# A change to a kernel

A Trainium2 kernel in raw Bass. Each change is traced through the code before it is run; then its result is given, and at the end why.

## The inputs

From the reference program:

~~~python
kernel_name = 'mk_conv_attn_hybrid_d4_conv_nhwc128_d0c0c3'
~~~

The reference program's inputs, by name, type and shape:

~~~text
x: float32 [4, 64, 64, 128]
L0_conv_w_in: float32 [128, 512]
L0_conv_conv_w: float32 [3, 3, 1, 256]
L0_conv_conv_b: float32 [256]
L0_conv_w_xproj: float32 [256, 40]
L0_conv_w_dt: float32 [8, 256]
L0_conv_b_dt: float32 [256]
L0_conv_A_log: float32 [256, 16]
L0_conv_D_param: float32 [256]
L0_conv_ln_w: float32 [256]
L0_conv_ln_b: float32 [256]
L0_conv_w_out: float32 [256, 128]
L1_conv_W_in: float32 [512, 128]
L1_conv_conv_w: float32 [256, 1, 3, 3]
L1_conv_conv_b: float32 [256]
L1_conv_x_proj_w: float32 [4, 40, 256]
L1_conv_dt_proj_w: float32 [4, 256, 8]
L1_conv_dt_proj_b: float32 [4, 256]
L1_conv_A_logs: float32 [1024, 16]
L1_conv_Ds: float32 [1024]
L1_conv_ln_w: float32 [256]
L1_conv_ln_b: float32 [256]
L1_conv_W_out: float32 [128, 256]
L2_attn_W1: float32 [256, 16]
L2_attn_b1: float32 [16]
L2_attn_w2: float32 [16, 1]
L2_attn_b2: float32 [1]
L2_ffn_gate_w: float32 [64, 128]
L2_ffn_gate_b: float32 [64]
L2_ffn_weight1: float32 [64, 129, 512]
L2_ffn_weight2: float32 [64, 513, 128]
L3_attn_Wq: float32 [128, 128]
L3_attn_bq: float32 [128]
L3_attn_Wk: float32 [128, 128]
L3_attn_bk: float32 [128]
L3_attn_Wv: float32 [128, 128]
L3_attn_bv: float32 [128]
L3_ffn_gate_w: float32 [64, 128]
L3_ffn_gate_b: float32 [64]
L3_ffn_weight1: float32 [64, 129, 512]
L3_ffn_weight2: float32 [64, 513, 128]
~~~

## The kernel

This version passes the check below. Parts that the changes do not touch are left out, as marked.

~~~python
import math
from contextlib import ExitStack
import concourse.bass as bass
from concourse import mybir
ALU = mybir.AluOpType
ACT = mybir.ActivationFunctionType
F32 = mybir.dt.float32
BF16 = mybir.dt.bfloat16
P = 128
L = 4096
W = 64
DI = 256
NS = 16
R = 8
T = 512
NCH = L // T
# ... lines 17 to 25 stand in the diff
NQ = NS // 2
NGR = DI // HP
A16, I8 = 16, 8
# ... lines 29 to 33 left out
Y0, B0, M0 = 0, 2, 6
def program(nc, t, res, cdram, out, batches):
    ctx = ExitStack()
    def sb(name, shape, dt=F32):
        return ctx.enter_context(nc.sbuf_tensor(name, shape, dt))
    with ctx:
        ps = ctx.enter_context(nc.psum_tensor("ps", [P, 8, T], F32))
        counting = []
        def sem(name, credit=True):
            s = ctx.enter_context(nc.semaphore(name))
            if credit:
                counting.append(s)
            return s
        ds = bass.ds
        ident = sb("ident", [P, P])
        pair = sb("pair", [P, HP])
        anti = sb("anti", [P, HP])
# ... lines 51 to 54 left out
        eps = sb("eps", [P, 2])
        lay = []
        for n, kk in ((0, 1), (1, K)):
# ... lines 58 to 64 stand in the diff
        xT = sb("xT", [P, L])
        V = sb("V", [P, 2, L])
        ypad = sb("ypad", [P, 2, PW * PW])
# ... lines 68 to 75 stand in the diff
            starts[name] = total
            total += words
        def region(name, words, skipped=0):
            return arena[:, starts[name] + skipped:starts[name] + skipped + words]
        def whole(name):
            return region(name, sizes[name])
        D = whole("D").rearrange("p (n j t) -> p n j t", n=NS, j=4)
        wide = whole("wide").rearrange("p (a g t) -> p a g t", a=2, g=NGR)
        square = whole("Cs").rearrange("p (a h t) -> p a h t", a=2, h=2)
# ... lines 85 to 92 stand in the diff
        cr = whole("cr")
        BTs = whole("BTs").rearrange("p (a x) -> p a x", a=2)
        carry = whole("carry").rearrange("p (k x) -> p k x", k=K)
        f_bias = region("du", L // I8)
# ... lines 97 to 103 stand in the diff
        w1f, w1g = sb("w1f", [P, P]), sb("w1g", [P, P])
        b1c, w2c, b2c = sb("b1c", [P, 1]), sb("w2c", [P, 1]), sb("b2c", [P, 1])
        own = sb("own", [P, I8])
        w2pick = sb("w2pick", [P, 4, 32])
        before = sb("before", [P, T + 3 * P], BF16)
# ... lines 109 to 111 left out
        tanh = [region("D", PASS, i * PASS) for i in range(8)]
        scores = whole("duT")
        scoresT = region("G", 4 * T)
        att = region("a", P)
        sel = region("a", 2 * T, T).rearrange("p (n t) -> p n t", t=T)
        Gf = whole("G")
        used = [0]
        def in_g(*shape):
            n = math.prod(shape)
            v = Gf[:, used[0]:used[0] + n]
            used[0] += n
            return v if len(shape) == 1 else v.rearrange("p (a b) -> p a b", a=shape[0])
        moe = [dict(gw=in_g(E64), gb=in_g(1), b1=in_g(4, E64), b2=in_g(P)) for _ in range(2)]
# ... lines 125 to 128 left out
        s_w = sem("weights_loaded", False)
        s_const = sem("constants_made", False)
        s_aexp = sem("decay_rates_made", False)
        bar = sem("stage_ended", False)
# ... lines 133 to 138 stand in the diff
            scan_sems.append(s)
            return s
        xp_done, cr_done = scan_sem("xproj_done"), scan_sem("c_b_ranks_copied")
        bt_ps, bt_done, c_sent = scan_sem("b_turned_psum"), scan_sem("b_turned"), scan_sem("c_in_dram")
        dt_done, ar_done = scan_sem("dt_done"), scan_sem("abs_relu_done")
# ... lines 144 to 149 left out
        g_done, ysum_done, evac = scan_sem("g_done"), scan_sem("ysum_done"), scan_sem("y_kept")
        carried = scan_sem("carry_saved")
        c_ready = [scan_sem(f"c_loaded{x}") for x in range(NCS)]
# ... lines 153 to 158 left out
        k_mu, k_yc, k_sq, k_var, k_rs = sem("mu_done"), sem("centred"), sem("squared"), sem("var_done"), sem("rstd")
        k_yn, k_yl, k_yg, k_op, k_res = sem("normed"), sem("affine"), sem("gated"), sem("out_proj"), sem("residual")
        l_mu, l_c, l_sq, l_var, l_rs, l_n = (sem("ln_mean"), sem("ln_centred"), sem("ln_squared"), sem("ln_var"),
# ... lines 162 to 185 left out
        def settled(e):
            e.sem_inc(waits_taken, 1)
# ... lines 188 to 192 left out
        def turned(v):
            return v[:, :, ::-1] if len(v.shape) == 3 else v[:, ::-1]
        def image(k, c):
            if k % 2 == 0:
                a = c * T if k == 0 else (NCH - 1) * T - c * T
                return Y[:, :, a:a + T].rearrange("p s (a b) -> p s a b", a=ROWS)
            a = c * ROWS if k == 1 else W - ROWS - c * ROWS
            return Y.rearrange("p s (h w) -> p s w h", w=W)[:, :, a:a + ROWS, :]
        def order(ly, k, c, h):
            if k % 2 == 0:
                return V[:, h, c * T:c * T + T]
            if ly == 0:
                return V[:, h, :].rearrange("p (h w) -> p w h", w=W)[:, c * ROWS:c * ROWS + ROWS, :]
            return V[:, h, :].rearrange("p (a g h w) -> p g a w h", a=4, g=4, h=16)[:, c // 2, 2 * (c % 2):2 * (c % 2) + 2]
        class Step:
            def __init__(s, ly, it):
# ... lines 209 to 211 left out
                s.opens = it % K == 0 if ly == 0 else True
                s.back = s.k >= 2
                s.turn_b = ly == 1 and s.back
                s.nat = NCH - 1 - s.c if s.back else s.c
                s.last = s.c == NCH - 1
                s.kw = s.k if ly == 1 else 0
        def plan(ly):
            return [Step(ly, it) for it in range(ITS)]
        def coming(its, st, ahead):
            nx = its[st.it + ahead] if st.it + ahead < ITS else None
            return nx if nx and nx.opens else None
        def built(ly, its, st, n):
            if n >= 2:
                nx = its[st.it + 1] if st.it + 1 < ITS else None
                return (nx, n - 2) if nx and nx.opens else None
            return (st, n + NS - 2) if st.it and st.opens else None
        def by_pool(ly, p, n):
            return n % 2 == 1 if p == 0 else ly == 1 and n in (0, 1, 9, 13, 14, 15)
# ... lines 230 to 237 stand in the diff
            x = B0 + 2 * (i % 2)
            return ps[:, x:x + 2, :].rearrange("p a t -> p (a t)").rearrange("p (t u) -> p u t", u=2)
        class Pe:
            def __init__(s, e):
                s.e = e
            def xproj(s, ly, st, used):
                e, w = s.e, lay[ly]
                if used:
                    e.wait_ge(dut_done, used)
# ... lines 247 to 270 stand in the diff
                e.wait_ge(delta_done, prepped)
                for j in range(4):
                    for h in range(2):
                        m = e.transpose(ps[:, M0 + j // 2, (j % 2) * 2 * P + h * P:(j % 2) * 2 * P + h * P + P],
                                        du[:, h, j * P:j * P + P], ident[:, :])
                m.then_inc(dut_ps, 1)
            def inputs(s, ly, st, n):
# ... lines 278 to 288 left out
                for j in range(4):
                    for u in range(2):
                        g = 2 * h + u
                        for r in range(2):
                            at = 2 * HP * 2 * (1 - r) + HP * (3 - j) if st.turn_b else 2 * HP * 2 * r + HP * j
                            for x in range(2):
# ... lines 295 to 306 stand in the diff
                    for h in range(2):
                        y = ps[:, Y0 + h, :]
                        v = order(1, k, c, h)
                        if len(v.shape) == 4:
                            y = y.rearrange("p (a b c) -> p a b c", a=2, b=16)
                        e.matmul(y, skip[:, k, h, :], v, start=False, stop=False)
            def ysum(s, ly, st, n):
                e, i = s.e, st.it * NS + n
# ... lines 315 to 325 stand in the diff
                                 start=(q == 0), stop=(q == NQ - 1))
                m.then_inc(ysum_done, 1)
            def run(s, ly):
# ... lines 329 to 332 left out
                s.turn_du(its[0], 1)
                s.inputs(ly, its[0], 0)
# ... lines 335 to 340 stand in the diff
                    for n in range(NS):
                        if n + 1 < NS:
                            s.inputs(ly, st, n + 1)
                        elif nx:
# ... lines 345 to 362 stand in the diff
            def copy_rows(s, st):
                e, p = s.e, st.p
# ... lines 365 to 371 stand in the diff
                e.activation(BTs[:, p % 2, :], ps[:, M0, 0:4 * NS], ACT.Copy).then_inc(bt_done, 1)
            def diagonal(s, ly, st, n):
# ... lines 374 to 377 left out
                for x in range(4):
                    i = e.activation(D[:, n, x, :], anti[:, :] if st.turn_b else pair[:, :], ACT.Copy,
                                     scale=BTs[:, p % 2, NS * x + n:NS * x + n + 1])
                i.then_inc(d_act, 1)
# ... lines 382 to 388 stand in the diff
                    e.wait_ge(rep_done, 64 * (p - 1))
                e.activation(tmp[:, h, :], ps[:, M0 + h, :], ACT.Abs, bias=bias)
                e.activation(delta[:, p % 2, h, :], ps[:, M0 + h, :], ACT.Relu, bias=bias).then_inc(ar_done, 1)
            def exp(s, st):
                e, p = s.e, st.p
                e.wait_ge(ar_done, 2 * p + 2)
                e.activation(tmp[:, :, :], tmp[:, :, :], ACT.Exp, scale=-1.0).then_inc(ex_done, 1)
            def log(s, st):
# ... lines 397 to 399 left out
                e.activation(ps[:, M0:M0 + 2, :], tmp[:, :, :], ACT.Ln, bias=1.0)
            def square(s, st, turned_du):
# ... lines 402 to 404 left out
                e.activation(du[:, :, :], tmp[:, :, :], ACT.Square, scale=math.sqrt(0.5)).then_inc(lnsq_done, 1)
            def copy_du(s, st):
                e, it = s.e, st.it
                e.wait_ge(dut_ps, it + 1)
                if it >= 2:
# ... lines 410 to 421 stand in the diff
                    return
                e.wait_ge(scan_done, 2 * i + 2)
                x = 2 * (i % NHS)
                e.activation(carry[:, st.k, 2 * n:2 * n + 2], H[:, x:x + 2, T - 1], ACT.Copy).then_inc(carried, 1)
            def decays(s, ly, st, n):
# ... lines 427 to 430 left out
                for u in range(2):
                    j = it * TILES + 2 * n + u
                    if j >= NA:
                        e.wait_ge(scan_done, j - NA + 1)
                    g = 2 * h + u
                    d = wide[:, st.p % 2, g, :]
                    e.activation(decay[:, j % NA, :], turned(d) if st.turn_b else d, ACT.Exp,
                                 scale=w["na"][:, st.kw, g, q:q + 1]).then_inc(a_ready, 1)
            def run(s, ly):
# ... lines 440 to 457 left out
                for st in its:
                    nx = its[st.it + 1] if st.it + 1 < ITS else None
                    prep, late = coming(its, st, 2), coming(its, st, 1)
                    for n in range(NS):
                        if n + 2 < NS:
                            s.decays(ly, st, n + 2)
                        elif nx:
# ... lines 465 to 467 left out
                        elif ly == 0 and st.it:
                            s.keep_state(its[st.it - 1], NS - 1)
                        if late and n == 0:
                            s.abs_relu(ly, late, 1)
                        if late and n == 1:
                            s.copy_b(late)
                            s.exp(late)
                        if late and n == 2:
# ... lines 476 to 483 stand in the diff
                            s.copy_rows(prep)
                        if prep and n == 15:
                            s.abs_relu(ly, prep, 0)
# ... lines 487 to 494 stand in the diff
            def softplus_max(s, st):
                e, p = s.e, st.p
                e.wait_ge(w_done, p + 1)
                e.tensor_tensor(ps[:, M0:M0 + 2, :], ps[:, M0:M0 + 2, :], du[:, :, :], ALU.max).then_inc(mx_done, 1)
            def softplus_add(s, st):
                e, p = s.e, st.p
                e.wait_ge(mx_done, p + 1)
                e.tensor_tensor(delta[:, p % 2], ps[:, M0:M0 + 2, :], delta[:, p % 2], ALU.add).then_inc(delta_done, 1)
            def scan(s, ly, st, n, h):
# ... lines 504 to 508 left out
                if h == 0 and i >= NHS:
                    e.wait_ge(g_done, i - NHS + 1)
                    if s.saved(i - NHS):
                        e.wait_ge(carried, s.saved(i - NHS))
                first = zero[:, :]
                if st.c:
                    first = carry[:, st.k if ly == 0 else 0, 2 * n + h:2 * n + h + 1]
                e.tensor_tensor_scan(H[:, 2 * (i % NHS) + h, :], decay[:, j % NA, :], b_pair(i)[:, h, :], first,
                                     ALU.mult, ALU.add).then_inc(scan_done, 1)
# ... lines 518 to 520 left out
            def keep_state(s, ly, st, n):
                e, i = s.e, st.it * NS + n
                if st.last or ly == 0:
                    return
                e.wait_ge(scan_done, 2 * i + 2)
                x = 2 * (i % NHS)
                e.tensor_reduce(carry[:, 0, 2 * n:2 * n + 2], H[:, x:x + 2, T - 1:T],
                                axis=mybir.AxisListType.X, op=ALU.add).then_inc(carried, 1)
            def keep_y(s, st):
                e = s.e
                e.wait_ge(ysum_done, NS * (st.it + 1))
                y = ps[:, Y0:Y0 + 2, :]
                y = (turned(y) if st.back else y).rearrange("p s (a b) -> p s a b", a=ROWS)
                m = image(st.k, st.c)
                if st.k == 0:
                    e.tensor_copy(m, y).then_inc(evac, 1)
                else:
                    if st.it:
                        e.wait_ge(evac, st.it)
                    e.tensor_tensor(m, m, y, ALU.add).then_inc(evac, 1)
            def run(s, ly):
# ... lines 542 to 544 left out
                for st in its:
                    prep = coming(its, st, 1)
                    for n in range(NS):
                        s.scan(ly, st, n, 0)
                        if n:
# ... lines 550 to 564 stand in the diff
            def small(s, st):
                e, p = s.e, st.p
                e.wait_ge(lnsq_done, p + 1)
                e.tensor_tensor(du[:, :, :], tmp[:, :, :], du[:, :, :], ALU.subtract).then_inc(w_done, 1)
            def inputs(s, ly, st):
# ... lines 570 to 573 left out
                for h in range(2):
                    u = order(ly, st.k % 2, st.nat, h)
                    d = delta[:, st.p % 2, h, :]
                    o = blocks(du[:, h, :])
                    if len(u.shape) == 4:
# ... lines 579 to 589 left out
            def diagonal(s, ly, st, n):
# ... lines 591 to 594 left out
                src = BTs[:, p % 2, n::NS].rearrange("p (j o) -> p j o", o=1).to_broadcast([P, 4, HP])
                mask = (anti if st.turn_b else pair)[:, :].rearrange("p (o t) -> p o t", o=1).to_broadcast([P, 4, HP])
                e.tensor_tensor(D[:, n], mask, src, ALU.mult).then_inc(d_pool, 1)
            def weigh(s, st, n):
                e, i = s.e, st.it * NS + n
                g = i // 2
                if n % 2 == 0:
                    e.wait_ge(c_ready[g % NCS], 32 * (g // NCS + 1))
                e.wait_ge(scan_done, 2 * i + 2)
                if i >= NGS:
                    e.wait_ge(ysum_done, i - NGS + 1)
                c = Cs[:, g % NCS:g % NCS + 1, :]
                c = turned(c) if st.turn_b else c
                e.tensor_tensor(G[:, 2 * (i % NGS):2 * (i % NGS) + 2, :], H[:, 2 * (i % NHS):2 * (i % NHS) + 2, :],
                                c.to_broadcast([P, 2, T]), ALU.mult).then_inc(g_done, 1)
# ... lines 610 to 629 left out
        class Sync:
            def __init__(s, e):
                s.e = e
            def send_c(s, ly, st):
                e, p = s.e, st.p
                e.wait_ge(cr_done, p + 1)
                if p >= 3:
# ... lines 637 to 643 stand in the diff
                    e.wait_ge(c_sent, 32 * (st.p + 1))
                if g >= NCS:
                    e.wait_ge(g_done, 2 * (g - NCS) + 2)
                x = g % NCS
                for u in range(2):
                    e.dma_start(Cs[HP * u:HP * u + HP, x, :], cdram[st.p % 3][2 * q + u:2 * q + u + 1, :].partition_broadcast(HP)).then_inc(c_ready[x], 16)
            def spread(s, ly, st):
                e, p = s.e, st.p
                e.wait_ge(delta_done, p + 1)
                if p >= 2:
                    e.wait_ge(scan_done, TILES * (st.it - (K if ly == 0 else 1)))
                for x in range(2):
                    for u in range(2):
                        e.dma_start(wide[HP * x:HP * x + HP, p % 2, u::2, :], delta[HP * u:HP * u + HP, p % 2, :, :]).then_inc(rep_done, 16)
# ... lines 658 to 677 left out
        def dve_front(e, ly, q):
# ... lines 679 to 692 left out
            e.tensor_tensor(gn[:, 5:6], gn[:, 4:5], gn[:, 4:5], ALU.mult).then_inc(gn_s, 1)
# ... lines 694 to 696 left out
            e.scalar_tensor_tensor(gn[:, 7:8], gn[:, 2:3], -1.0, gn[:, 6:7], ALU.mult, ALU.mult).then_inc(gn_v, 1)
# ... lines 698 to 701 left out
            for c in range(NCH):
                if c >= 2:
                    e.wait_ge(pr_done, of(q, 2 * (c - 2) + 1, 2 * NCH))
                e.tensor_scalar(xn[:, c % 2, :], xT[:, c * T:c * T + T], gn[:, 6:7], gn[:, 7:8],
                                ALU.mult, ALU.add).then_inc(xn_done, 1)
            for p in range(CP):
# ... lines 708 to 711 left out
                dst = acc[:, p % 2, :].rearrange("p (a b) -> p a b", a=16)
                for tap in range(9):
                    src = padv[:, 1, 16 * p + tap // 3:16 * p + tap // 3 + 16, tap % 3:tap % 3 + W]
                    if tap == 0:
                        e.tensor_scalar(dst, src, w["cw"][:, 1, 0:1], w["cb"][:, 1:2], ALU.mult, ALU.add).then_inc(cvd_done, 1)
                    else:
                        e.wait_ge(cvd_done, of(q, 9 * p + tap - 1, 9 * CP))
                        e.scalar_tensor_tensor(dst, src, w["cw"][:, 1, tap:tap + 1], dst, ALU.mult, ALU.add).then_inc(cvd_done, 1)
            if ly == 0:
                for n, h in enumerate((1, 0)):
# ... lines 722 to 726 left out
                    e.tensor_scalar(Y[:, h, :], V[:, h, :], dall[:, h:h + 1], None, ALU.mult).then_inc(yi_done, 1)
# ... lines 728 to 756 left out
        def act_front(e, ly, q):
            w = lay[ly]
            e.wait_ge(gn_v, of(q, 2, 4))
            e.activation(gn[:, 6:7], gn[:, 4:5], ACT.Ln, bias=eps[:, 0:1]).then_inc(gn_a, 1)
            e.wait_ge(gn_a, of(q, 0, 2))
            e.activation(gn[:, 6:7], gn[:, 6:7], ACT.Exp, scale=-0.5).then_inc(gn_a, 1)
            e.wait_ge(border, of(q, 0, 1))
            for c in range(NCH):
                for h in range(2):
                    e.wait_ge(pr_done, of(q, 2 * c + h, 2 * NCH))
                    e.activation(padv[:, h, 1 + ROWS * c:1 + ROWS * c + ROWS, 1:1 + W],
                                 ps[:, 2 + 2 * (c % 2) + h, :].rearrange("p (a b) -> p a b", a=ROWS),
                                 ACT.Copy).then_inc(pad_done, 1)
            def silu(dst_h, row, rows, src, bias):
                if ly == 0:
                    e.activation(V[:, dst_h, row * W:(row + rows) * W], src, ACT.Silu, bias=bias).then_inc(silu_done, 1)
                else:
                    hg, wh = row // 16, row % 16
                    v = V[:, dst_h, hg * 1024:hg * 1024 + 1024].rearrange("p (g a b) -> p a g b", g=4, a=16)
                    e.activation(v[:, wh:wh + rows], src.rearrange("p (a g b) -> p a g b", a=rows, g=4),
                                 ACT.Silu, bias=bias).then_inc(silu_done, 1)
            for h, c in turns:
                if h == 0:
                    e.wait_ge(cv_done, of(q, c, NCH))
                    silu(0, ROWS * c, ROWS, ps[:, 6 + c % 2, :], w["cb"][:, 0:1])
                else:
                    e.wait_ge(cvd_done, of(q, 9 * c + 8, 9 * CP))
                    silu(1, 16 * c, 16, acc[:, c % 2, :], 0.0)
        def dve_back(e, ly, q):
# ... lines 786 to 791 stand in the diff
            def centre(c):
                e.wait_ge(k_mu, of(q, c, NCH))
                if c >= 2:
                    e.wait_ge(k_yn, of(q, 2 * (c - 2) + 1, 2 * NCH))
                for h in range(2):
                    e.tensor_tensor(yc[:, c % 2, h, :], Y[:, h, c * T:c * T + T], ps[:, c % 2, :], ALU.subtract).then_inc(k_yc, 1)
            def norm(c):
                e.wait_ge(k_rs, of(q, 2 * c + 1, 2 * NCH))
# ... lines 800 to 806 stand in the diff
                e.tensor_tensor(yn[:, c % 2], yn[:, c % 2], V[:, :, c * T:c * T + T], ALU.mult).then_inc(k_yg, 1)
            def add(c):
                e.wait_ge(k_op, of(q, c, NCH))
                e.tensor_tensor(xT[:, c * T:c * T + T], xT[:, c * T:c * T + T], ps[:, 4 + c % 2, :], ALU.add).then_inc(k_res, 1)
# ... lines 811 to 819 left out
        def pe_back(e, ly, q):
# ... lines 821 to 836 left out
            def var(c):
                e.wait_ge(k_sq, of(q, c, NCH))
                if c >= 2:
                    e.wait_ge(k_rs, of(q, 2 * (c - 2), 2 * NCH))
# ... lines 841 to 857 left out
        def act_back(e, ly, q):
# ... lines 859 to 863 left out
            settled(e)
            e.preload_act_table_set("natural_log_exp_and_others")
            def squared(c):
# ... lines 867 to 869 left out
                e.activation(square[:, c % 2], delta[:, c % 2], ACT.Square).then_inc(k_sq, 1)
            def rstd(c):
# ... lines 872 to 880 stand in the diff
                    e.activation(normed[:, c % 2, h, :], normed[:, c % 2, h, :], ACT.Identity, scale=w["lw"][:, h:h + 1],
                                 bias=w["lb"][:, h:h + 1]).then_inc(k_yl, 1)
# ... lines 883 to 889 left out
        def ln_pe(e, q, src):
            def mu(c):
                if c >= 2:
                    e.wait_ge(l_c, of(q, c - 2, NCH))
                e.matmul(ps[:, c % 2, :], mean128[:, :].to_broadcast([P, P]), src(c), start=True, stop=True).then_inc(l_mu, 1)
            def var(c):
                e.wait_ge(l_sq, of(q, c, NCH))
                if c >= 2:
                    e.wait_ge(l_rs, of(q, 2 * (c - 2), 2 * NCH))
                e.matmul(ps[:, 2 + c % 2, :], mean128[:, :].to_broadcast([P, P]), tmp[:, c % 2, :], start=True, stop=True).then_inc(l_var, 1)
# ... lines 900 to 904 left out
        def ln_act(e, q, dst):
            for i in range(NCH + 1):
                if i < NCH:
# ... lines 908 to 910 left out
                    e.activation(tmp[:, i % 2, :], dst(i), ACT.Square).then_inc(l_sq, 1)
                if i >= 1:
                    c = i - 1
# ... lines 914 to 922 stand in the diff
                    e.wait_ge(l_mu, of(q, i, NCH))
                    e.tensor_tensor(dst(i), src(i), ps[:, i % 2, :], ALU.subtract).then_inc(l_c, 1)
# ... lines 925 to 931 stand in the diff
        passes = [(J, off, min(PASS, J * T - off)) for J in range(1, JB + 1) for off in range(0, J * T, PASS)]
        NP1 = [len([x for x in passes if x[0] == J]) for J in range(1, JB + 1)]
        TOT_P = 4 * sum(NP1)
        TOT_B = 4 * sum(J * 4 for J in range(1, JB + 1)) // 4
        def walk(e, b, run):
            np_, nb_ = 0, 0
            for J in range(1, JB + 1):
                mine = [x for x in passes if x[0] == J]
                settled(e)
# ... lines 941 to 966 left out
        def val(i, per=1, n=0):
            return i * per + (CR + n + 1)
        def pe_attn(e, b):
            ln_pe(e, b, cols(xT))
            for c in range(NCH):
                e.wait_ge(l_n, of(b, c, NCH))
# ... lines 973 to 978 left out
            e.wait_ge(l_rs, of(b, 2 * NCH - 1, 2 * NCH))
# ... lines 980 to 1024 left out
            def turn_out(blk):
                e.wait_ge(att_s, val(blk))
                e.transpose(ps[:, 7, 0:P], att, ident[:, :]).then_inc(at_ps, 1)
# ... lines 1028 to 1031 left out
        def act_attn(e, b):
            ln_act(e, b, cols(a_xn))
            for c in range(NCH):
                e.wait_ge(g_ps, of(b, c, NCH))
                e.activation(a_g[:, c * T:c * T + T], ps[:, 6 + c % 2, :], ACT.Identity, bias=b1c[:, :]).then_inc(g_rdy, 1)
            for c in range(NCH):
                e.wait_ge(tk_ps, of(b, c, NCH))
                e.activation(tok[:, 4 * c:4 * c + 4, 0:P], ps[:, c % 2, :].rearrange("p (a d) -> p a d", a=4),
                             ACT.Copy).then_inc(tk_rdy, 1)
# ... lines 1041 to 1044 left out
            def block_(J, r, blk, mine, prev):
# ... lines 1046 to 1049 left out
                for i, (off, N, p, bank) in enumerate(mine):
                    if i:
                        prev = (J, blk, mine[i - 1])
                    for u in range(4):
                        e.wait_ge(sc_mm, val(p, 4, u) - 2)
                        for c in range(4):
                            e.activation(tanh[(4 * u + c) % NT][:, 0:N], a_g[:, off:off + N], ACT.Tanh,
                                         bias=row_bias[:, 4 * c + u:4 * c + u + 1]).then_inc(th_done, 1)
                        if prev and u == 0:
                            exp(prev)
            def exp(prev):
# ... lines 1061 to 1063 left out
                e.activation(scores[:, 0:N], ps[:, 0:N // T, :].rearrange("p a t -> p (a t)"), ACT.Exp,
                             bias=b2c[:, :]).then_inc(e_done, 1)
# ... lines 1066 to 1107 left out
        B = batches
# ... lines 1109 to 1233 left out
        class ActTail:
            def norm(s, e, q, b):
                ln_act(e, q, cols(img(b)))
            def logits(s, e, f):
                for b in range(B):
                    for c in range(NCH):
# ... lines 1240 to 1242 left out
                        e.activation(logit[a:a + E64, b // 2, c * T:c * T + T], ps[a:a + E64, c % 2, :], ACT.Identity,
                                     bias=moe[f]["gb"][a:a + E64, :]).then_inc(lg_rdy, 1)
# ... lines 1245 to 1284 left out
            def attend(s, e, b):
# ... lines 1286 to 1290 left out
                for c in range(NCH):
# ... lines 1292 to 1294 left out
                    e.activation(tmp[:, c % 2, :], ps[:, c % 2, :], ACT.Identity, scale=kvs[:, NCH:NCH + 1],
                                 bias=kvs[:, NCH + 1:NCH + 2]).then_inc(q_out, 1)
        class DveTail:
# ... lines 1298 to 1318 left out
            def pool(s, e, f):
                e.memset(group_in[:, :, :, :], 0.0).then_inc(c_out, 1)
                for sb in range(32):
# ... lines 1322 to 1324 left out
                    e.tensor_copy(Cs[:, sb % 2, 0:P * B], ps[:, 4 + sb % 2, 0:P * B]).then_inc(c_tok, 1)
# ... lines 1326 to 1329 left out
            def experts(s, e, f):
                def step(h, o):
                    if h:
# ... lines 1333 to 1335 left out
                        e.tensor_copy(group_in[:, u, :, 0:B], pooled[:, 0:B, ds(EG * g, EG)].rearrange("p b e -> p e b")).then_inc(d_in, 1)
# ... lines 1337 to 1357 left out
            def attend(s, e, b):
# ... lines 1359 to 1367 left out
                e.tensor_tensor(kvs[:, NCH + 1:NCH + 2], kvs[:, NCH:NCH + 1], qkvb[:, 0:1], ALU.mult).then_inc(q_sum, 1)
                for c in range(NCH):
                    e.wait_ge(q_out, val(b * NCH + c))
                    x = cols(xT)(c)
                    e.tensor_tensor(x, x, tmp[:, c % 2, :], ALU.add).then_inc(q_add, 1)
# ... lines 1373 to 1380 left out
        class SyncTail(PoolTail):
            def experts(s, e, f):
                m = f + 2
                def load(g, u):
                    i = g + f * NGRP
                    e.wait_ge(d_h, val(i) - 2)
                    e.dma_start(slots[2 * u].rearrange("p (e h) -> p e h", e=EG),
                                t[f"u1_{m}"][ds(EG * g, EG), 0:P, :].rearrange("e d h -> d e h")).then_inc(d_w1[u], 16)
                    e.wait_ge(d_o, val(i) - 2)
                    e.dma_start(slots[2 * u + 1].rearrange("p (e h) -> p e h", e=EG),
                                t[f"u2_{m}"][ds(EG * g, EG), 0:HID, :].rearrange("e (p c) o -> p e (c o)", c=4)).then_inc(d_w2[u], 16)
# ... lines 1392 to 1394 left out
        def tail(e, x, load, store):
# ... lines 1396 to 1405 left out
            for f in range(2):
# ... lines 1407 to 1416 left out
                for b in range(B):
# ... lines 1418 to 1421 left out
                    if f == 0:
# ... lines 1423 to 1426 left out
                        store(res, b)
# ... lines 1428 to 1434 left out
        def _(e):
            n = 0
            for ly, w in enumerate(lay):
# ... lines 1438 to 1445 stand in the diff
            assert n == N_WEIGHTS
            with e.Fori(0, batches) as b:
                e.dma_start(xT[:], t["xT"][ds(b, 1)].rearrange("a p l -> (a p) l")).then_inc(s_x, 16)
                e.wait_ge(s_x, b * 16 + 16)
# ... lines 1450 to 1458 stand in the diff
                e.wait_ge(s_store, b * 16 + 16)
                settled(e)
                barrier(e, b * (NSTG + 2) + (NSTG + 1))
            loads = [B * 16]
            def load(what, b):
                if what == "weights":
                    for dst, name in ((wq, "wq"), (wk, "wk"), (wv, "wv"), (qkvb, "qkvb")):
                        e.dma_start(dst, t[name]).then_inc(s_w, 16)
                    for m, w in zip((2, 3), moe):
                        for name in ("gw", "gb", "b1", "b2"):
                            e.dma_start(w[name], t[f"{name}_{m}"]).then_inc(s_w, 16)
                    e.wait_ge(s_w, 16 * (N_WEIGHTS + 12))
                else:
                    e.dma_start(xT[:], res[b]).then_inc(s_x, 16)
# ... lines 1473 to 1475 left out
            def store(dst, b):
                e.dma_start(dst[b], xT[:]).then_inc(s_store, 16)
# ... lines 1478 to 1481 left out
        def _(e):
            e.memset(ident[:], 0.0).then_inc(s_const, 1)
# ... lines 1484 to 1488 left out
            e.memset(eps[:, 0:1], 1e-5).then_inc(s_const, 1)
            e.memset(eps[:, 1:2], 1e-10).then_inc(s_const, 1)
# ... lines 1491 to 1493 left out
            for s in counting:
                e.nop().then_inc(s, CR)
# ... lines 1496 to 1498 left out
            e.affine_select(out=anti[:], in_=anti[:], compare_op=ALU.not_equal, fill=1.0, base=1 - HP,
                            pattern=[[1, HP]], channel_multiplier=1).then_inc(s_const, 1)
# ... lines 1501 to 1508 left out
            e.affine_select(out=anti[:], in_=anti[:], compare_op=ALU.not_equal, fill=1.0, base=1 - P,
                            pattern=[[1, HP]], channel_multiplier=1).then_inc(s_const, 1)
# ... lines 1511 to 1528 left out
        def _(e):
            e.wait_ge(s_w, 16 * N_WEIGHTS)
            for ly, w in enumerate(lay):
                e.tensor_scalar(w["na"][:], w["na"][:], 85.0, None, ALU.min).then_inc(s_aexp, 1)
                kk = w["kk"]
# ... lines 1534 to 1542 left out
            for ly, w in enumerate(lay):
                e.tensor_scalar(w["na"][:], w["na"][:], -1.0, None, ALU.mult).then_inc(s_aexp, 1)
# ... lines 1545 to 1559 left out
        def _(e):
# ... lines 1561 to 1563 left out
            for ly, w in enumerate(lay):
                e.activation(w["na"][:], w["na"][:], ACT.Exp).then_inc(s_aexp, 1)
# ... lines 1566 to 1584 left out
        def _(e):
            e.wait_ge(s_w, 16 * N_WEIGHTS)
            x = Pe(e)
            with e.Fori(0, batches) as b:
# ... lines 1589 to 1595 left out
                    barrier(e, b * (NSTG + 2) + (3 + 3 * ly))
                pe_attn(e, b)
# ... lines 1598 to 1604 stand in the diff
    from concourse import mybir as _mybir
    from concourse.bass_utils import run_bass_kernel_spmd as _run
    i = {k: np.asarray(v) for k, v in inputs.items()}
    B = i["x"].shape[0]
    def halves(a):
        return a.reshape(a.shape[0], 2, P, -1).transpose(2, 0, 1, 3)
    def pairs(a):
        return a.reshape(a.shape[0], NGR, HP, NQ, 2).transpose(4, 2, 0, 1, 3).reshape(P, a.shape[0], NGR, NQ)
    def c_b_ranks(a):
        return np.concatenate([a[..., R + NS:], a[..., R:R + NS], a[..., :R]], axis=-1)
    a = {"xT": i["x"].reshape(B, L, P).transpose(0, 2, 1)}
    c0, c1 = "L0_conv_", "L1_conv_"
    a["win0"], a["win1"] = i[c0 + "w_in"], i[c1 + "W_in"].T
    a["cw0"] = halves(i[c0 + "conv_w"].reshape(1, 9, DI).transpose(0, 2, 1))[:, 0]
    a["cw1"] = halves(i[c1 + "conv_w"].reshape(1, DI, 9))[:, 0]
# ... lines 1620 to 1655 left out
    res = nc.dram_tensor("residual_dram", (B, P, L), _mybir.dt.float32, kind="Internal").ap()
# ... lines 1657 to 1660 left out
~~~

## The check

Each version is built for the chip and then run in the instruction-level simulator with its race detector on. The run must end, and the outputs must be finite and agree with the reference within bounds. A version can fail by a data race, a semaphore race, a deadlock, NaN or inf, wrong values, a read of memory that it has not written, or a refusal by the build. The simulator fills memory that was never written with NaN and refuses most reads of bytes that still belong to an earlier tile.

## Change 1, to the kernel above

~~~diff
--- before.py
+++ after.py
@@ -17,9 +17,10 @@
 TILES = 2 * NS
 K = 4
 ITS = K * NCH
-NA, NHS, NGS, NCS = 6, 3, 3, 4
+NA, NHS, NGS, NCS = 6, 4, 6, 4
 PW = W + 2
 CR = 64
+LAG = (2, 1, 1, 2, 2, 1, 1, 1, 1, 1, 2, 1, 2, 1, 2, 1)
 ROWS = T // W
 XR = 40
 HP = P // 2
@@ -58,7 +59,7 @@
             lay.append(dict(
                 kk=kk,
                 win=sb(f"win{n}", [P, 2 * DI]), cw=sb(f"cw{n}", [P, 2, 9]), cb=sb(f"cb{n}", [P, 2]),
-                wx=sb(f"wx{n}", [P, kk, 2, XR]), wdt=sb(f"wdt{n}", [XR, kk, DI]),
+                wx=sb(f"wx{n}", [P, kk, 2, XR]), wdt=sb(f"wdt{n}", [CR + XR, kk, DI]),
                 dtb=sb(f"dtb{n}", [P, kk, 2]), na=sb(f"na{n}", [P, kk, NGR, NQ]),
                 dd=sb(f"dd{n}", [P, kk, 2]), dsum=sb(f"dsum{n}", [P, 2, 2]),
                 lw=sb(f"lw{n}", [P, 2]), lb=sb(f"lb{n}", [P, 2]), wo=sb(f"wo{n}", [P, 2, P])))
@@ -68,8 +69,8 @@
         Y = ypad[:, :, 0:L]
         skip = ypad[:, :, L:L + 2 * P].rearrange("p d (h e) -> p d h e", h=2)
         dall = sb("dall", [P, 2])
-        sizes = dict(D=NS * 4 * HP, Cs=NCS * T, delta=4 * T, wide=2 * NGR * T, tmp=2 * T, H=2 * NHS * T, G=2 * NGS * T, a=NA * T,
-                     duT=4 * T, du=2 * T, cr=T, BTs=2 * 4 * NS, carry=K * TILES)
+        sizes = dict(D=NS * 4 * HP, Cs=NCS * T, delta=4 * T, wide=2 * NGR * T, tmp=2 * T, H=6 * T, G=6 * T, a=NA * T,
+                     duT=4 * T, du=2 * T, cr=T // 2, BTs=2 * 4 * NS, carry=K * TILES, spare=T // 2)
         arena = sb("arena", [P, sum(sizes.values())])
         starts, total = {}, 0
         for name, words in sizes.items():
@@ -85,8 +86,9 @@
         Cs = whole("Cs").rearrange("p (n t) -> p n t", t=T)
         delta = whole("delta").rearrange("p (a h t) -> p a h t", a=2, h=2)
         tmp = whole("tmp").rearrange("p (h t) -> p h t", h=2)
-        H = whole("H").rearrange("p (n t) -> p n t", t=T)
-        G = whole("G").rearrange("p (n t) -> p n t", t=T)
+        rstds = whole("H").rearrange("p (n t) -> p n t", t=T)
+        H = xT[:, :].rearrange("p (n t) -> p n t", t=T)
+        G = arena[:, starts["H"]:starts["H"] + 2 * NGS * T].rearrange("p (n t) -> p n t", t=T)
         decay = whole("a").rearrange("p (n t) -> p n t", t=T)
         duT = whole("duT").rearrange("p (a j d) -> p a j d", a=2, j=4)
         du = whole("du").rearrange("p (h t) -> p h t", h=2)
@@ -97,7 +99,7 @@
         row_bias = sb("row_bias", [P, A16])
         stats = sb("stats", [P, NCH, 6])
         gn = sb("gn", [P, 8])
-        xn = G[:, 0:2, :]
+        xn = region("G", 2 * T).rearrange("p (n t) -> p n t", t=T)
         diag = region("a", 9 * P).rearrange("p (a t) -> p a t", a=9)
         acc = region("H", 4 * T).rearrange("p (b t) -> p b t", b=2)
         normed = whole("duT").rearrange("p (a h t) -> p a h t", a=2, h=2)
@@ -133,6 +135,8 @@
         waits_taken = sem("waits_taken", False)
         s_x = sem("image_loaded", False)
         s_store = sem("result_stored", False)
+        x_kept = sem("image_kept_in_dram", False)
+        x_back = [sem(f"image_back{c}", False) for c in range(NCH)]
         scan_sems = []
         def scan_sem(name):
             s = sem(name, False)
@@ -230,8 +234,6 @@
         def built_count(ly, p, n):
             own = by_pool(ly, p, n)
             return sum(1 for x in range(p * NS + n + 1) if by_pool(ly, x // NS, x % NS) == own)
-        def by_block(v):
-            return v.rearrange("p (r j t) -> p j r t", r=2, j=4)
         def blocks(v):
             return v.rearrange("p (j r t) -> p j r t", r=2, j=4)
         def b_pair(i):
@@ -247,24 +249,32 @@
                 kx = st.k % 2 if ly == 1 else 0
                 cx = st.nat if ly == 1 else st.c
                 for h in range(2):
-                    src, dst = order(ly, kx, cx, h), ps[0:XR, M0, :]
-                    if len(src.shape) == 4:
-                        dst = dst.rearrange("p (a b c) -> p a b c", a=2, b=16)
-                    m = e.matmul(dst, w["wx"][:, st.kw, h, :], src, start=(h == 0), stop=(h == 1))
+                    src = order(ly, kx, cx, h)
+                    for r in range(2):
+                        dst = ps[CR * r:CR * r + XR, M0, 0:T // 2]
+                        if len(src.shape) == 4:
+                            half, dst = src[:, r], dst.rearrange("p (b c) -> p b c", b=16)
+                        else:
+                            half = src[:, T // 2 * r:T // 2 * r + T // 2]
+                        m = e.matmul(dst, w["wx"][:, st.kw, h, :], half, start=(h == 0), stop=(h == 1))
                 m.then_inc(xp_done, 1)
             def turn_b(s, st):
                 e = s.e
                 e.wait_ge(ar_done, 2 * st.p + 1)
                 for j in range(4):
-                    m = e.matmul(ps[:, M0, NS * j:NS * j + NS], cr[0:32, j * P:j * P + P], ident[0:32, NS:2 * NS],
-                                 start=True, stop=True)
+                    for r in range(2):
+                        m = e.matmul(ps[HP * r:HP * r + HP, M0, NS * j:NS * j + NS], cr[CR * r:CR * r + 32, j * HP:j * HP + HP],
+                                     ident[CR * r:CR * r + 32, CR * r + NS:CR * r + 2 * NS], start=True, stop=True)
                 m.then_inc(bt_ps, 1)
             def dt(s, ly, st):
                 e, w = s.e, lay[ly]
                 e.wait_ge(cr_done, st.p + 1)
-                for h in range(2):
-                    e.matmul(by_block(ps[:, M0 + h, :]), w["wdt"][32:XR, st.kw, h * P:h * P + P], cr[32:XR, :],
-                             start=True, stop=True).then_inc(dt_done, 1)
+                for x in range(2):
+                    for r in range(2):
+                        h = x ^ r
+                        m = e.matmul(ps[:, M0 + h, T // 2 * r:T // 2 * r + T // 2], w["wdt"][CR * r + 32:CR * r + XR, st.kw, h * P:h * P + P],
+                                     cr[CR * r + 32:CR * r + XR, :], start=True, stop=True)
+                m.then_inc(dt_done, 1)
             def turn_du(s, st, prepped):
                 e = s.e
                 e.wait_ge(du_done, 2 * st.it + 2)
@@ -295,12 +305,6 @@
                                 m = e.matmul(b[HP * x:HP * x + HP, u, at:at + HP], duT[HP * r:HP * r + HP, it % 2, j, g * HP:g * HP + HP],
                                              D[HP * r:HP * r + HP, 2 * q + x, j, :], start=True, stop=True)
                 m.then_inc(b_ready, 1)
-            def kept(s, st):
-                e, k, c = s.e, st.k, st.c
-                for h in range(2):
-                    y = ps[:, Y0 + h, :]
-                    y = turned(y) if st.back else y
-                    e.matmul(y.rearrange("p (a b) -> p a b", a=ROWS), ident[:, :], image(k, c)[:, h], start=False, stop=False)
             def skipped(s, st):
                 e, k, c = s.e, st.k, st.c
                 if k < 2:
@@ -315,11 +319,6 @@
                 q, h = n // 2, n % 2
                 if n == 0 and st.it:
                     e.wait_ge(evac, st.it)
-                if n == NS // 2:
-                    if ly == 0:
-                        s.kept(st)
-                    else:
-                        s.skipped(st)
                 e.wait_ge(g_done, i + 1)
                 for u in range(2):
                     m = e.matmul(ps[HP * u:HP * u + HP, Y0 + h, :], pair[:, :], G[:, 2 * (i % NGS) + u, :],
@@ -335,6 +334,7 @@
                 if its[1].opens:
                     s.xproj(ly, its[1], 1)
                     s.dt(ly, its[1])
+                summed = 0
                 for st in its:
                     nx = its[st.it + 1] if st.it + 1 < ITS else None
                     prep, late = coming(its, st, 2), coming(its, st, 1)
@@ -345,18 +345,21 @@
                             s.inputs(ly, nx, 0)
                         if late and n == 0:
                             s.turn_b(late)
+                        if ly == 1 and n == 7:
+                            s.skipped(st)
                         if nx and n == 10:
                             s.turn_du(nx, nx.p + 1)
                         if prep and n == 12:
                             s.xproj(ly, prep, st.it + 2)
                         if prep and n == 14:
                             s.dt(ly, prep)
-                        if n >= 2:
-                            s.ysum(ly, st, n - 2)
-                        elif st.it:
-                            s.ysum(ly, its[st.it - 1], n + NS - 2)
-                s.ysum(ly, its[-1], NS - 2)
-                s.ysum(ly, its[-1], NS - 1)
+                        to = st.it * NS + n - 1 - LAG[n]
+                        while summed < to:
+                            s.ysum(ly, its[summed // NS], summed % NS)
+                            summed += 1
+                while summed < ITS * NS:
+                    s.ysum(ly, its[summed // NS], summed % NS)
+                    summed += 1
         class Act:
             def __init__(s, e):
                 s.e = e
@@ -365,7 +368,7 @@
                 e.wait_ge(xp_done, p + 1)
                 if p:
                     e.wait_ge(c_sent, 32 * p)
-                e.activation(blocks(cr[0:XR, :]), by_block(ps[0:XR, M0, :]), ACT.Copy).then_inc(cr_done, 1)
+                e.activation(cr[0:CR + XR, :], ps[0:CR + XR, M0, 0:T // 2], ACT.Copy).then_inc(cr_done, 1)
             def copy_b(s, st):
                 e, p = s.e, st.p
                 e.wait_ge(bt_ps, p + 1)
@@ -382,7 +385,7 @@
             def abs_relu(s, ly, st, h):
                 e, p = s.e, st.p
                 bias = lay[ly]["dtb"][:, st.kw, h:h + 1]
-                e.wait_ge(dt_done, 2 * p + h + 1)
+                e.wait_ge(dt_done, p + 1)
                 if h == 0 and p:
                     e.wait_ge(delta_done, p)
                 if h == 0 and p >= 2:
@@ -410,12 +413,6 @@
                     e.wait_ge(b_ready, NS * (it - 1))
                 e.activation(duT[:, it % 2].rearrange("p j d -> p (j d)"), ps[:, M0:M0 + 2, :].rearrange("p a t -> p (a t)"),
                              ACT.Copy).then_inc(dut_done, 1)
-            def keep_y(s, st):
-                e = s.e
-                e.wait_ge(ysum_done, NS * (st.it + 1))
-                y = ps[:, Y0:Y0 + 2, :]
-                y = turned(y) if st.back else y
-                e.activation(image(st.k, st.c), y.rearrange("p s (a b) -> p s a b", a=ROWS), ACT.Copy).then_inc(evac, 1)
             def keep_state(s, st, n):
                 e, i = s.e, st.it * NS + n
                 if st.last:
@@ -476,8 +473,6 @@
                             s.log(late)
                         if late and n == 3:
                             s.square(late, st.it + 1)
-                        if ly == 0 and st.it and n == 2:
-                            s.keep_y(its[st.it - 1])
                         if nx and n == 11:
                             s.copy_du(nx)
                         if prep and n == 13:
@@ -487,8 +482,6 @@
                         made = built(ly, its, st, n)
                         if made and not by_pool(ly, made[0].p, made[1]):
                             s.diagonal(ly, *made)
-                if ly == 0:
-                    s.keep_y(its[-1])
         class Dve:
             def __init__(s, e):
                 s.e = e
@@ -550,15 +543,14 @@
                             s.keep_state(ly, st, n - 1)
                         elif st.it:
                             s.keep_state(ly, its[st.it - 1], NS - 1)
-                        if ly == 1 and st.it and n == 2:
+                        if st.it and n == 3:
                             s.keep_y(its[st.it - 1])
                         s.scan(ly, st, n, 1)
                         if prep and n == 6:
                             s.softplus_max(prep)
                         if prep and n == 7:
                             s.softplus_add(prep)
-                if ly == 1:
-                    s.keep_y(its[-1])
+                s.keep_y(its[-1])
         class Pool:
             def __init__(s, e):
                 s.e = e
@@ -637,7 +629,7 @@
                     e.wait_ge(g_done, NS * (st.it - 2 * (K if ly == 0 else 1)))
                 for r in range(2):
                     e.dma_start(cdram[p % 3].rearrange("n (r j t) -> n r j t", r=2, j=4)[:, r],
-                                blocks(cr[0:NS, :])[:, :, r, :]).then_inc(c_sent, 16)
+                                cr[CR * r:CR * r + NS, :].rearrange("p (j t) -> p j t", j=4)).then_inc(c_sent, 16)
             def load_c(s, st, q):
                 e, g = s.e, st.it * (NS // 2) + q
                 if q == 0 and st.opens:
@@ -786,6 +778,7 @@
             for c in range(NCH):
                 if c >= 2:
                     e.wait_ge(zp, of(q, 2 * (c - 2) + 1, 2 * NCH))
+                e.wait_ge(x_back[c], q * 16 + 16)
                 e.tensor_scalar(xn[:, c % 2, :], xT[:, c * T:c * T + T], gn[:, 6:7], gn[:, 7:8],
                                 ALU.mult, ALU.add).then_inc(zx, 1)
             yc, yn = delta, normed
@@ -800,7 +793,7 @@
                 if c >= 2:
                     e.wait_ge(k_op, of(q, c - 2, NCH))
                 for h in range(2):
-                    e.tensor_tensor(yn[:, c % 2, h, :], yc[:, c % 2, h, :], H[:, c % 2, :], ALU.mult).then_inc(k_yn, 1)
+                    e.tensor_tensor(yn[:, c % 2, h, :], yc[:, c % 2, h, :], rstds[:, c % 2, :], ALU.mult).then_inc(k_yn, 1)
             def gate(c):
                 for h in range(2):
                     e.wait_ge(k_yl, of(q, 2 * c + h, 2 * NCH))
@@ -872,9 +865,9 @@
                 e.wait_ge(k_var, of(q, c, NCH))
                 if c >= 2:
                     e.wait_ge(k_yn, of(q, 2 * (c - 2) + 1, 2 * NCH))
-                e.activation(H[:, 2 + c % 2, :], ps[:, 2 + c % 2, :], ACT.Ln, bias=eps[:, 0:1]).then_inc(k_rs, 1)
+                e.activation(rstds[:, 2 + c % 2, :], ps[:, 2 + c % 2, :], ACT.Ln, bias=eps[:, 0:1]).then_inc(k_rs, 1)
                 e.wait_ge(k_rs, of(q, 2 * c, 2 * NCH))
-                e.activation(H[:, c % 2, :], H[:, 2 + c % 2, :], ACT.Exp, scale=-0.5).then_inc(k_rs, 1)
+                e.activation(rstds[:, c % 2, :], rstds[:, 2 + c % 2, :], ACT.Exp, scale=-0.5).then_inc(k_rs, 1)
             def affine(c):
                 for h in range(2):
                     e.wait_ge(k_yn, of(q, 2 * c + h, 2 * NCH))
@@ -914,9 +907,9 @@
                     e.wait_ge(l_var, of(q, c, NCH))
                     if c >= 2:
                         e.wait_ge(l_n, of(q, c - 2, NCH))
-                    e.activation(H[:, 2 + c % 2, :], ps[:, 2 + c % 2, :], ACT.Ln, bias=eps[:, 0:1]).then_inc(l_rs, 1)
+                    e.activation(rstds[:, 2 + c % 2, :], ps[:, 2 + c % 2, :], ACT.Ln, bias=eps[:, 0:1]).then_inc(l_rs, 1)
                     e.wait_ge(l_rs, of(q, 2 * c, 2 * NCH))
-                    e.activation(H[:, c % 2, :], H[:, 2 + c % 2, :], ACT.Exp, scale=-0.5).then_inc(l_rs, 1)
+                    e.activation(rstds[:, c % 2, :], rstds[:, 2 + c % 2, :], ACT.Exp, scale=-0.5).then_inc(l_rs, 1)
         def ln_dve(e, q, src, dst):
             for i in range(NCH + 1):
                 if i < NCH:
@@ -925,7 +918,7 @@
                 if i >= 1:
                     c = i - 1
                     e.wait_ge(l_rs, of(q, 2 * c + 1, 2 * NCH))
-                    e.tensor_tensor(dst(c), dst(c), H[:, c % 2, :], ALU.mult).then_inc(l_n, 1)
+                    e.tensor_tensor(dst(c), dst(c), rstds[:, c % 2, :], ALU.mult).then_inc(l_n, 1)
         def cols(v):
             return lambda c: v[:, c * T:c * T + T]
         JB = L // T
@@ -1438,8 +1431,9 @@
                 for name in ("win", "cw", "cb", "wx", "dtb", "na", "dd", "lw", "lb", "wo"):
                     e.dma_start(w[name][:], t[f"{name}{ly}"]).then_inc(s_w, 16)
                     n += 1
-                e.dma_start(w["wdt"][32:XR], t[f"wdt{ly}"]).then_inc(s_w, 16)
-                n += 1
+                for r in range(2):
+                    e.dma_start(w["wdt"][CR * r + 32:CR * r + XR], t[f"wdt{ly}"]).then_inc(s_w, 16)
+                    n += 1
             for dst, name in ((w1f, "w1f"), (w1g, "w1g"), (b1c, "b1c"), (w2c, "w2c"), (b2c, "b2c")):
                 e.dma_start(dst[:], t[name]).then_inc(s_w, 16)
                 n += 1
@@ -1450,9 +1444,16 @@
                 settled(e)
                 barrier(e, b * (NSTG + 2))
                 for ly in range(2):
+                    source = (t["xT"], res)[ly][ds(b, 1)].rearrange("a p l -> (a p) l")
+                    if ly == 1:
+                        e.dma_start(source, xT[:]).then_inc(x_kept, 16)
+                        e.wait_ge(x_kept, b * 16 + 16)
+                        settled(e)
                     barrier(e, b * (NSTG + 2) + (1 + 3 * ly))
                     Sync(e).run(ly)
                     barrier(e, b * (NSTG + 2) + (2 + 3 * ly))
+                    for c in range(NCH):
+                        e.dma_start(xT[:, c * T:c * T + T], source[:, c * T:c * T + T]).then_inc(x_back[c], 16)
                     barrier(e, b * (NSTG + 2) + (3 + 3 * ly))
                 barrier(e, b * (NSTG + 2) + NSTG)
                 e.dma_start(res[ds(b, 1)].rearrange("a p l -> (a p) l"), xT[:]).then_inc(s_store, 16)
@@ -1598,7 +1599,7 @@
                 barrier(e, b * (NSTG + 2) + NSTG)
                 barrier(e, b * (NSTG + 2) + (NSTG + 1))
             tail(e, PeTail(), lambda *a: None, lambda *a: None)
-N_WEIGHTS = 2 * 11 + 5
+N_WEIGHTS = 2 * 12 + 5
 def kernel(**inputs):
     import numpy as np
     import concourse.bacc as _bacc
~~~

### Trace

1. The hunks, in order.
- Constants: NHS 3 to 4, NGS 3 to 6, new table LAG.
- `wdt` tile grows to 104 rows.
- `sizes`: H and G fixed at 6T each, `cr` halved, `spare` added.
- H moves onto `xT`, G spans regions H and G, `rstds` takes region H.
- `xn` is named by region.
- New semaphores `x_kept` and `x_back[0..7]`.
- `by_block` removed. `xproj`, `turn_b`, `dt`, `copy_rows` and `send_c` use two partition halves at 0 and 64. `dt_done` is incremented once per prep.
- PE: `kept` removed, `skipped` moved to trip 7, `ysum` paced by LAG.
- ACT: `keep_y` and its two calls removed.
- DVE: `keep_y` now runs for both layers, at n == 3 and at the end.
- `dve_back` waits on `x_back`; four LayerNorm lines use `rstds`.
- Sync: second `wdt` load, save of xT to `res`, eight reloads. N_WEIGHTS becomes 29.

2. Arena. H (6T) and G (6T) are adjacent in the dict, so `starts["H"]` plus 2*6*T covers exactly both. `cr` plus `spare` equals the old T, so the total is unchanged. H needs 2*4 = 8 slots of 512, which is 4096, the width of `xT`. All indices fit.

3. xT as H. Is the image lost? For layer 0 the reload source is `t["xT"]`, and xT still equals it when layer 0's scan starts. For layer 1, `e.dma_start(source, xT[:]).then_inc(x_kept, 16)` and its wait precede barrier 4, after which scans write. The reload is issued after barrier 2+3*ly, when the scans are over. `x_back[c]` gains 16 per layer, and DVE waits `q*16+16` before the `xn` read of column block c. The residual `add` comes later on DVE. If q counts layers (its definition is left out), the values 16, 32, 48 match. Closed by that wait and the barriers.

4. `xproj`. Outputs are ps[0:40] and ps[64:104] of bank 6, columns 0:256. Does the second `start=True` clear the first group? The Trainium skill's PSUM page gives the zero region as bank times written quadrants; these are quadrants 0-1 and 2-3, so the groups are independent. Shapes: layer 0 has kx = 0, hence a two-dimensional source; layer 1 with k odd gives [P,2,16,16], and `src[:, r]` is [P,16,16] against b=16. Both hold.

5. `copy_rows` reads rows 0:104, including 40:64, which `xproj` does not write. Are those bytes unwritten? The front's convolution fills `ps[:, 6 + c % 2, :]`, read by ACT over all partitions, so bank 6 holds finite data. Rows 40:64 of `cr` are used by nothing printed: C rows are 0:16 and 64:80, B comes from 0:32 and 64:96, ranks from 32:40 and 96:104.

6. `turn_b`: `ident[64:96, 80:96]` selects local rows 16..31, which are B. Output partition 64r+t matches the old (r t) order. `dt`: half r goes to columns 256r, which is time order; both `wdt` copies are loaded at 32 and 96, matching `cr`. Row starts 32 and 96 are legal per the Trainium skill's TensorE page. `dt_done` p+1 follows the last of four matmuls, which complete in program order by the same page. Counts: 12 loads per layer, 2*12+5 = 29.

7. LAG. At trip n, `to` is base+n-1-LAG[n]. n=1 gives base-1, n=2 gives base, n=3 gives base, n=4 gives base+1, n=6 gives base+4, n=15 gives base+13. Deadlock over Y? `ysum(base-1)` is issued at n=2; DVE's `keep_y` at n=3 waits NS*it, which is then reachable; `ysum(base)` at n=4 waits evac. PE's `inputs(5)` needs scan 3, after `keep_y`, which needs only sums already issued. Pool's `weigh(i)` needs ysum count i-5, and the sums trail by at most about four. The ring turns. `skipped` at n=7 follows sums 0..3, so both `start=True` sums are past, and it precedes the stops.

8. Removed block, layer 0. Old `kept` added `image(k, c)` into the Y bank by identity for every step, for every k, and ACT then wrote the sum back. So the earlier contents of Y entered each layer-0 result. Who takes that over? DVE `keep_y`, unchanged in the diff:
`if st.k == 0: e.tensor_copy(m, y)` else `e.tensor_tensor(m, m, y, ALU.add)`.
It has no `ly` parameter and no layer test.

9. What does Y hold when layer 0 begins its scan? `dve_front` has, under `if ly == 0`, `e.tensor_scalar(Y[:, h, :], V[:, h, :], dall[:, h:h + 1], None, ALU.mult)`: the skip term V times the combined D. Layer 1 instead gets its skip through `s.skipped` on PE, called only when `ly == 1`. Under the new code, the layer-0 steps with k = 0 copy over `Y[:, :, c*T:c*T+T]` for c = 0..7, which together cover all 4096 columns. Every initial value of Y is overwritten, so the skip term disappears.

10. Is more lost? The line defining k is left out, but layer 0 has `opens = it % K == 0` and `carry[:, st.k if ly == 0 else 0 ...]`, so k cycles fastest. At it=1 (k=1, c=0) eight image columns over all rows are added. At it=4 (k=0, c=1) the copy replaces rows 8..15, wiping the k=1 sums there; the reversed k=2 sums at the image's end are wiped by later c. Even if k were the slow index, step 9's loss would remain.

11. Does any neighbour restore it? The only new Y users are `keep_y` calls; `Y` is not rewritten from V elsewhere in the printed scan code. Is there a race first? The copy has no evac wait, but its `ysum_done` wait of NS*(it+1) follows `ysum` n=0, which waited evac >= it. Ordered, so the loss is deterministic and finite.

12. Weighing. The remaining accesses close: the reload of xT by the `x_back` waits, the split ranks by their quadrants, the G ring by its six pairs. The certain fault is layer 0's k == 0 copy over an accumulator that must be added to. The skip term and other directions' contributions vanish from every image, with no ordering violation and no NaN. The forecast is a finished run with finite outputs outside the bounds.

Verdict before the run: it gives wrong values (chance of passing: 5 in 100).

### Result

The version failed with a data race.

~~~text
PsumBankConflict: PSUM bank conflict (core 0): PE WRITE(ps) and the earlier PE WRITE(ps) both use PSUM bank 7, partitions 0-31, and nothing orders them: the earlier instruction is PE instruction #96 and engine PE is only synchronized with PE instructions through #94. PSUM collision: two Tensor Engine matmuls from different row tiles (stationary operands at SBUF partitions 96 and 32, tiling mode 32x128) write the same PSUM bank quadrant (partitions 0-127 and 0-127) without ordering. The PE array runs different row tiles of one tiling mode concurrently; on trn2 this is NRT error 1004 (PSUM_COLLISION) at 4 or more fp32 columns per matmul and silently wrong sums at 1-2 columns.
Prior Instruction I-31645 :  PE Matmult out=[dt.float32@ps_set+3840:[[4096, 128], [1, 256]]] in=[dt.float32@arena_set+2556928:[[26368, 8], [1, 256]], dt.float32@wdt0_set+24704:[[256, 8], [1, 128]]] start_tensor_calc=True stop_tensor_calc=True tile_size=(32, 128) tile_position=(96, 0) 
Current Instruction I-31646 :  PE Matmult out=[dt.float32@ps_set+3584:[[4096, 128], [1, 256]]] in=[dt.float32@arena_set+869376:[[26368, 8], [1, 256]], dt.float32@wdt0_set+8320:[[256, 8], [1, 128]]] start_tensor_calc=True stop_tensor_calc=True tile_size=(32, 128) tile_position=(32, 0) 
~~~

## Trying a fix

The message names two matmuls of `dt` in bank 7. Instruction #96 has its stationary operand at partition 96 and writes h = 1, columns 256:512 (x = 0, r = 1). The next one has partition 32 and writes h = 1, columns 0:256 (x = 1, r = 0). With `h = x ^ r`, each x pass uses two banks, but the second pass enters both banks from the other row tile. The new split of `dt` set this off; step 6 relied on completion order, which does not keep row tiles apart. The repair must complete pass 0 before pass 1: one increment per pass and a wait between them. `turn_b` writes different quadrants, so it needs none. Steps 8 to 10 also hold: layer 0 must add at k = 0, so `keep_y` needs the layer.

~~~diff
--- before.py
+++ after.py
@@ -275,5 +275,7 @@
                         m = e.matmul(ps[:, M0 + h, T // 2 * r:T // 2 * r + T // 2], w["wdt"][CR * r + 32:CR * r + XR, st.kw, h * P:h * P + P],
                                      cr[CR * r + 32:CR * r + XR, :], start=True, stop=True)
-                m.then_inc(dt_done, 1)
+                    m.then_inc(dt_done, 1)
+                    if x == 0:
+                        e.wait_ge(dt_done, 2 * st.p + 1)
             def turn_du(s, st, prepped):
                 e = s.e
@@ -386,5 +388,5 @@
                 e, p = s.e, st.p
                 bias = lay[ly]["dtb"][:, st.kw, h:h + 1]
-                e.wait_ge(dt_done, p + 1)
+                e.wait_ge(dt_done, 2 * p + 2)
                 if h == 0 and p:
                     e.wait_ge(delta_done, p)
@@ -520,5 +522,5 @@
                 e.tensor_reduce(carry[:, 0, 2 * n:2 * n + 2], H[:, x:x + 2, T - 1:T],
                                 axis=mybir.AxisListType.X, op=ALU.add).then_inc(carried, 1)
-            def keep_y(s, st):
+            def keep_y(s, ly, st):
                 e = s.e
                 e.wait_ge(ysum_done, NS * (st.it + 1))
@@ -526,5 +528,5 @@
                 y = (turned(y) if st.back else y).rearrange("p s (a b) -> p s a b", a=ROWS)
                 m = image(st.k, st.c)
-                if st.k == 0:
+                if ly == 1 and st.k == 0:
                     e.tensor_copy(m, y).then_inc(evac, 1)
                 else:
@@ -545,5 +547,5 @@
                             s.keep_state(ly, its[st.it - 1], NS - 1)
                         if st.it and n == 3:
-                            s.keep_y(its[st.it - 1])
+                            s.keep_y(ly, its[st.it - 1])
                         s.scan(ly, st, n, 1)
                         if prep and n == 6:
@@ -551,5 +553,5 @@
                         if prep and n == 7:
                             s.softplus_add(prep)
-                s.keep_y(its[-1])
+                s.keep_y(ly, its[-1])
         class Pool:
             def __init__(s, e):
~~~

The wait for 2p+1 orders both cross-tile pairs, in bank 7 and in bank 6, and `abs_relu` waits for 2p+2, so the counts close. PE waits only on its own issued matmuls, which adds no deadlock. Layer 0 now adds onto the skip term, with `evac` ordering successive updates. The risk lies in code the first run never reached: the image reload, the larger rings, layer 1, and the first layer-0 read of Y after the left-out barrier. These traced clean, so passing is more likely than not. Chance of passing: 76 in 100.

The patched version passed the check.

The pass confirms that the patch cures the race; it was not run on a chip. No run tested the `keep_y` hunks alone, so the lost skip term stays a reading of the code. The wait gives up the overlap of the two `dt` passes and the single increment per prep. "The repair must complete pass 0 before pass 1" is too strong: giving each row tile its own bank would also do.

## Why change 1 failed

The deciding rule is in the message and, as the Trainium skill's PSUM page has it, in the memory itself: row tiles of one tiling mode run concurrently, and software must order two of them that write one bank quadrant. A chip would be harmed: the page measured error 1004 at 4 or more columns, and here there are 256. Before change 1, each `dt` matmul used `w["wdt"][32:XR...]`, one row tile, with a bank per h.

The trace in hindsight. Step 6 fell short: it took the order of the four `dt` matmuls from their completing in program order, without asking which bank each row tile writes. The TensorE page does say that matmuls start and end in order, but the PSUM page makes different row tiles on one bank quadrant an exception that software must order. Expanding `h = x ^ r` beside `ps[:, M0 + h, ...]` gives banks 6, 7, 7, 6 from rows 32, 96, 32, 96, which shows the clash. Step 12's "the split ranks by their quadrants" is therefore false for `dt`: quadrants separate the `xproj` and `turn_b` outputs, whereas each `dt` output covers all four. Step 12's forecast of a finished run with finite outputs is false too, since the run stopped on this race. Step 1 also miscounts, without bearing on the result: six lines, not four, take `rstds` in place of `H`.

The fault of steps 8 to 10 looks real: `if st.k == 0` copies over layer 0's preset Y. No run showed its numeric effect, since the race stopped the first run, and the patched version already tests `if ly == 1 and st.k == 0`.

To carry over. When a change splits a small-K matmul over several row starts, list the bank, quadrants and row tile of each matmul. Any two writes from different row tiles of one tiling mode to one bank quadrant, next to each other or not, need ordering even though both are on TensorE.
